# A change to a kernel

A Trainium2 kernel in raw Bass. Each change is traced through the code before it is run; then its result is given, and at the end why.

## The inputs

From the reference program:

~~~python
kernel_name = 'mk_dlrm_tower_d1_rec_r8_01dc1e'
~~~

The reference program's inputs, by name, type and shape:

~~~text
dense_ctx: float32 [1024, 16]
ids: int32 [1024, 32]
tbl_0: float32 [125000, 16]
tbl_1: float32 [1250, 16]
tbl_2: float32 [1000, 16]
tbl_3: float32 [125000, 16]
tbl_4: float32 [125000, 16]
tbl_5: float32 [1250, 16]
tbl_6: float32 [12500, 16]
tbl_7: float32 [1250, 16]
tbl_8: float32 [1000, 16]
tbl_9: float32 [1000, 16]
tbl_10: float32 [1250, 16]
tbl_11: float32 [125000, 16]
tbl_12: float32 [1250, 16]
tbl_13: float32 [12500, 16]
tbl_14: float32 [1250, 16]
tbl_15: float32 [1250, 16]
tbl_16: float32 [1000, 16]
tbl_17: float32 [1000, 16]
tbl_18: float32 [12500, 16]
tbl_19: float32 [125000, 16]
tbl_20: float32 [125000, 16]
tbl_21: float32 [1250, 16]
tbl_22: float32 [125000, 16]
tbl_23: float32 [125000, 16]
tbl_24: float32 [12500, 16]
tbl_25: float32 [125000, 16]
tbl_26: float32 [125000, 16]
tbl_27: float32 [125000, 16]
tbl_28: float32 [12500, 16]
tbl_29: float32 [125000, 16]
tbl_30: float32 [12500, 16]
tbl_31: float32 [1000, 16]
W_top1: float32 [272, 512]
b_top1: float32 [512]
W_top2: float32 [512, 256]
b_top2: float32 [256]
W_top3: float32 [256, 1]
L0_rec_W0: float32 [128, 1024]
L0_rec_b0: float32 [128]
L0_rec_W1: float32 [128, 2048]
L0_rec_b1: float32 [128]
L0_rec_W2: float32 [128, 2048]
L0_rec_b2: float32 [128]
~~~

## The kernel

This version passes the check below. Parts that the changes do not touch are left out, as marked.

~~~python
from contextlib import ExitStack
import concourse.bass as bass
from concourse import mybir
ALU = mybir.AluOpType
AXIS = mybir.AxisListType
ACT = mybir.ActivationFunctionType
F32 = mybir.dt.float32
F32R = mybir.dt.float32r
I32 = mybir.dt.int32
U32 = mybir.dt.uint32
P = 128
FIELDS = 32
EMBED = 16
HALF = 64
QUAD = 4
COLS = QUAD * P
TILES_PER_BLOCK = EMBED // QUAD
ITEM = 2
GROUP = 4
CHUNKS = FIELDS * HALF // P
GROUPS = CHUNKS // GROUP
ITEMS = CHUNKS // ITEM
XROWS = FIELDS + FIELDS // 2
# ... lines 24 to 29 left out
TOP1, TOP2 = 512, 256
def number(t):
    return TILES_PER_BLOCK * t[0] + t[1]
# ... lines 33 to 36 left out
TAIL = (0, -1)
SLOT = [(1, 0), (1, 1), (2, 0), (1, 2), (2, 1), (1, 3), (0, 0), (2, 2), TAIL, (1, 4), (0, 1),
        (2, 3), (1, 5), (2, 4), (1, 6), (2, 5), (1, 7), (2, 6), (2, 7)]
EARLY = {-1: [TAIL, (0, 0), (0, 1)],
         0: [(1, 0), (1, 1), (0, 0), (1, 2), TAIL, (1, 3), (0, 1), (1, 4), (1, 5), (1, 6), (1, 7)]}
TURN_AFTER = {-1: (0, 1), 0: (1, 4)}
START = 2
WHOLE, BY_POOL, BY_DVE = range(3)
SPLIT = (BY_POOL, BY_DVE)
# ... lines 46 to 54 left out
def kind_of(item, last):
    if item[0] < 2 or item == WHOLE2:
        return WHOLE
    return BY_DVE if last and item in LAST_BY_DVE else BY_POOL
# ... lines 59 to 66 left out
def of_kind(items, kind, last=False):
    return [x for x in items if x != TAIL and kind_of(x, last) == kind]
class Plan:
    def __init__(self, tiles):
        self.tiles = tiles
        self.steady = [len(of_kind(SLOT, kind)) for kind in (WHOLE, *SPLIT)]
        assert all(TILES_PER_BLOCK * n % ring == 0 for n, ring in zip(self.steady, RING))
    def items(self, s):
        return slot_items(number(s), self.tiles) if isinstance(s[0], int) else SLOT
    def is_last(self, s):
        return isinstance(s[0], int) and number(s) == self.tiles
    def kind(self, s, item):
        return kind_of(item, self.is_last(s))
    def before(self, kind, n):
        return sum(len(of_kind(slot_items(m, self.tiles), kind)) for m in range(-1, n))
    def rank(self, s, item):
        return of_kind(self.items(s), self.kind(s, item), self.is_last(s)).index(item)
    def entry(self, s, item):
        kind = self.kind(s, item)
        if isinstance(s[0], int):
            return self.before(kind, number(s)) + self.rank(s, item)
        return TILES_PER_BLOCK * self.steady[kind] * s[0] + self.before(kind, s[1]) + self.rank(s, item)
    def place(self, s, item, ring):
        kind = self.kind(s, item)
        if isinstance(s[0], int):
            return self.entry(s, item) % ring[kind]
        return (self.before(kind, s[1]) + self.rank(s, item)) % ring[kind]
def dlrm_tower(nc, dense_ctx, ids, tables, w_top1, b_top1, w_top2, b_top2, w_top3,
# ... lines 95 to 97 left out
    TILES = BLOCKS * TILES_PER_BLOCK
    assert len(tables) == FIELDS
    plan = Plan(TILES)
    LAST0, LAST1, LAST2 = (0, GROUP // ITEM - 1), (1, ITEMS - 1), (2, ITEMS - 1)
    with ExitStack() as ctx:
        def sb(name, shape, dt=F32):
            return ctx.enter_context(nc.sbuf_tensor(name, shape, dt))
        def sb_at(name, shape, dt=F32):
            size = BYTES
            for n in shape[1:]:
                size *= n
            tensor = sb(name, shape, dt)
            return tensor, nc.sbuf_base - size
        def over(name, shape, dt, address):
            return nc.alloc_sbuf_tensor_at(name, shape, dt, offset=address)
        def ps(name, shape):
            return ctx.enter_context(nc.psum_tensor(name, shape, F32))
        def sem(name):
            return ctx.enter_context(nc.semaphore(name))
# ... lines 117 to 124 left out
        wt_dense_parts = sb("wt_dense_parts", [P, TOP1], F32R)
        ident = sb("ident", [P, P])
        bias0 = sb("bias0", [P, 1])
        bias1 = sb("bias1", [P, 1])
        bias_kept = sb("bias_kept", [P, 1])
        bias_last = sb("bias_last", [P, 1])
        neg_last = sb("neg_last", [P, 1])
        last_tiles = sb("last_tiles", [P, 1])
        bt1 = sb("bt1", [P, TOP1 // P])
        bt2 = sb("bt2", [P, TOP2 // P])
        ids_sb = sb("ids_sb", [P, BLOCKS, FIELDS], I32)
        ids_now = sb("ids_now", [P, FIELDS], I32)
        emb, emb_at = sb_at("emb", [P, FIELDS, EMBED])
        looked_up = sb("looked_up", [P, FIELDS, EMBED])
# ... lines 139 to 145 stand in the diff
        tail_high, tail_high_at = sb_at("tail_high", [P, COLS], F32R)
        tail_parts, tail_parts_at = sb_at("tail_parts", [P, COLS], F32R)
        high = [None] + [[sb(f"high{kind}{r}", [P, ITEM, COLS], F32R) for r in range(RING[kind])]
                         for kind in SPLIT]
        unsplit, low = [None], [None]
        for kind in SPLIT:
            unsplit.append([])
            low.append([])
            for r in range(RING[kind]):
                raw, raw_at = sb_at(f"unsplit{kind}{r}", [P, ITEM, COLS])
                unsplit[kind].append(raw)
                low[kind].append(over(f"low{kind}{r}", [P, ITEM, COLS], F32R, raw_at))
        kept = [sb(f"kept{p}", [P, COLS]) for p in range(KEPT)]
        acc_kept = sb("acc_kept", [P, COLS])
        acc_last = sb("acc_last", [P, COLS])
        z_kept, z_kept_at = sb_at("z_kept", [P, batch])
# ... lines 162 to 168 stand in the diff
        wt1_high = over("wt1_high", WT, F32R, shifted_at + 2 * TOP1 * BYTES)
        wt2 = over("wt2", WT, F32, emb_at)
        wt2_low = over("wt2_low", WT, F32R, emb_at)
        wt2_high = over("wt2_high", WT, F32R, four_times_at)
        hidden1 = over("hidden1", [P, 2 * TOP1 // P, TOP1], F32, spread_at[0])
        hidden1_low = over("hidden1_low", [P, 2 * TOP1 // P, TOP1], F32R, spread_at[0])
        hidden1_high = over("hidden1_high", [P, 2 * TOP1 // P, TOP1], F32R, spread_at[0] + 2 * TOP1 // P * TOP1 * BYTES)
        y0 = ps("y0", [P, COLS])
        y1 = ps("y1", [P, COLS])
        y2 = [ps(f"y2_{p}", [P, COLS]) for p in range(2)]
        h0 = [ps(f"h0_{p}", [P, COLS]) for p in range(2)]
        h1 = ps("h1", [P, COLS])
        xT = ps("xT", [P, COLS])
        prep = [bank[:, :].rearrange("p (a b) -> p a b", b=P) for bank in y2]
        s_ids = sem("s_ids")
        s_w0 = sem("s_w0")
        s_w1 = sem("s_w1")
        s_w2 = sem("s_w2")
        s_ordered = sem("s_ordered")
        s_dense = sem("s_dense")
        s_biases = sem("s_biases")
        s_wt1 = sem("s_wt1")
# ... lines 191 to 197 stand in the diff
        s_turned = sem("s_turned")
        s_stored = sem("s_stored")
        s_w_high = sem("s_w_high")
        s_tail_w = sem("s_tail_w")
        s_clear = sem("s_clear")
        s_denseT = sem("s_denseT")
        s_dense_high = sem("s_dense_high")
        s_dense_parts = sem("s_dense_parts")
        s_now = sem("s_now")
        s_block = sem("s_block")
        s_looked = sem("s_looked")
        s_emb = sem("s_emb")
        s_four = sem("s_four")
        s_xT = sem("s_xT")
        s_xrows = sem("s_xrows")
        s_xcols = sem("s_xcols")
        s_unwrapped = sem("s_unwrapped")
        s_rotated = sem("s_rotated")
# ... lines 216 to 228 stand in the diff
        s_h0 = sem("s_h0")
        s_h1 = sem("s_h1")
        s_kept0 = sem("s_kept0")
        s_kept1 = sem("s_kept1")
        s_sum_kept = sem("s_sum_kept")
        s_sum2 = sem("s_sum2")
        s_z = sem("s_z")
        s_top_high = sem("s_top_high")
        s_top_low = sem("s_top_low")
        s_hidden_low = sem("s_hidden_low")
        s_top = sem("s_top")
        s_relu = sem("s_relu")
        s_row = sem("s_row")
        s_out = sem("s_out")
        flat = lambda ap: ap.rearrange("p a b -> p (a b)")
        w1_raw = flat(spread[0][:, 0:6, :])
        w2_raw = flat(spread[0][:, 6:12, :])
        w0_raw = flat(spread[0][:, 12:14, :])
        w0_wide = flat(spread[1][:, 9:13, :])
        w0_dist = flat(spread[0][:, 14:16, :])
        w_turned = [flat(prod[r][:, :, :]) for r in range(4)]
        dense_wide = flat(spread[1][:, 0:2, :]).rearrange("p (n c) -> p n c", c=P)
# ... lines 251 to 259 stand in the diff
                     (2, 0, 0): xT, (2, 0, 1): y0, (2, 1, 0): xT, (2, 1, 1): y0,
                     (3, 0, 0): y2[0], (3, 1, 0): y2[1]}
        PREP_GROUPS = 2 + 2 * GROUPS
        block = ctx.enter_context(nc.Block())
        @block.sync
        def _(sp):
            sp.dma_start(ids_sb[:, :, :], ids.rearrange("(n p) f -> p n f", p=P)).then_inc(s_ids, 16)
            sp.dma_start(w0_raw, w0[:, :]).then_inc(s_w0, 16)
            ALL, MORE = FIELDS * HALF, (CHUNKS + WRAP - FIELDS) * HALF
            for to, of in ((slice(0, ALL), slice(0, ALL)), (slice(ALL, ALL + MORE), slice(0, MORE))):
                sp.dma_start(w1_raw[0:HALF, to], w1[HALF:P, of]).then_inc(s_w1, 16)
                sp.dma_start(w1_raw[HALF:P, to], w1[0:HALF, of]).then_inc(s_w1, 16)
            for to, of in ((slice(0, ALL), slice(0, ALL)), (slice(ALL, ALL + MORE), slice(0, MORE))):
                sp.dma_start(w2_raw[:, to], w2[:, of]).then_inc(s_w2, 16)
            for to, of in ((bias0[HALF:P, :], b0[HALF:P]), (bias1[0:HALF, :], b1[HALF:P]),
                           (bias_kept[0:HALF, :], b0[0:HALF]), (bias_kept[HALF:P, :], b1[0:HALF]),
                           (bias_last[:, :], b2)):
                sp.dma_start(to, of.rearrange("(p a) -> p a", a=1)).then_inc(s_biases, 16)
            def store_x(t):
                sp.wait_ge(s_xrows, number(t) + 1)
                sp.dma_start(xcols[number(t)], xrows[:, :]).then_inc(s_xcols, 16)
            def load_shifted(t):
                x = xcols[number(t)]
# ... lines 283 to 294 stand in the diff
                if not (isinstance(t[0], int) and number(t) < 2):
                    item = (2, GROUP // ITEM * (g + 1) - 1)
                    sp.wait_ge(s_made[plan.kind(after(t, -1), item)], plan.entry(after(t, -1), item) + 1)
                sp.dma_start(spread[k % 2][:, GROUP * g:GROUP * (g + 1), :],
                             bass.AP(x.tensor, x.offset + GROUP * g * COLS,
                                     [[2 * COLS, P // RUN], [0, RUN], [1, GROUP * COLS]])
                             ).then_inc(s_spread[k % 2][g], 16)
            def load_factors(t):
                store_x(t)
                load_shifted(t)
                load_spread(after(t, -1), GROUPS - 1)
                for g in range(GROUPS - 1):
                    load_spread(t, g)
            sp.wait_ge(s_clear, 2)
            for a in range(P // COPY):
                lanes = slice(COPY * a, COPY * a + DENSE)
                sp.dma_start(dense_wide[:, :, lanes], dense_ctx.rearrange("(n p) c -> p n c", p=P)).then_inc(s_dense, 16)
                sp.dma_start(wt_dense[lanes, :], w_top1[2 * P:2 * P + DENSE, :]).then_inc(s_dense, 16)
            sp.dma_start(wt3[:, :], w_top3.rearrange("(c p) n -> p (c n)", p=P), allow_slow_non_contiguous=True).then_inc(s_top_b, 16)
            sp.dma_start(bt1[:, :], b_top1.rearrange("(c p) -> p c", p=P), allow_slow_non_contiguous=True).then_inc(s_top_b, 16)
            sp.dma_start(bt2[:, :], b_top2.rearrange("(c p) -> p c", p=P), allow_slow_non_contiguous=True).then_inc(s_top_b, 16)
            sp.wait_ge(s_stored, PREP_GROUPS)
            store_x((0, 0))
            sp.wait_ge(s_xcols, 16)
# ... lines 319 to 322 left out
            sp.wait_ge(s_dense_parts, 1)
            sp.wait_ge(s_first, 2 * len(FIRST_ORDER))
            sp.wait_ge(s_xcols, 16 * 2)
# ... lines 326 to 333 left out
            with sp.Fori(0, BLOCKS - 1) as i:
# ... lines 335 to 338 left out
            sp.wait_ge(s_made[WHOLE], plan.entry((BLOCKS - 1, TILES_PER_BLOCK - 2), LAST0) + 1)
            sp.dma_start(wt1[:, :].rearrange("p (c n) -> p c n", n=TOP1),
                         w_top1[0:2 * P, :].rearrange("(c p) n -> p c n", p=P)).then_inc(s_wt1, 16)
            sp.wait_ge(s_four, TILES)
            sp.dma_start(wt2[:, :].rearrange("p (c n) -> p c n", n=TOP2),
                         w_top2.rearrange("(c p) n -> p c n", p=P)).then_inc(s_wt2, 16)
            for n in range(2):
                sp.wait_ge(s_row, n + 1)
                sp.dma_start(out.rearrange("b a -> a b")[:, TOP1 * n:TOP1 * (n + 1)],
                             y_rows[n][0:1, :]).then_inc(s_out, 16)
            sp.wait_ge(s_out, 32)
        @block.gpsimd
        def _(pool):
            pool.memset(ident[:, :], 0.0).then_inc(s_ones, 1)
# ... lines 353 to 359 stand in the diff
                pool.wait_ge(s_now, b + 1)
                pool.sem_inc(s_block, 1)
            def begin(b):
                pool.wait_ge(s_looked, 16 * FIELDS * b)
                pool.wait_ge(s_emb, b)
                next_ids(b)
            def look_up(f):
                pool.indirect_dma_start(
                    out=looked_up[:, f, :], out_offset=None, in_=tables[f][:, :],
                    in_offset=bass.IndirectOffsetOnAxis(ap=ids_now[:, f:f + 1].bitcast(U32), axis=0),
                ).then_inc(s_looked, 16)
            def split_low(s, item):
                e, kind = plan.entry(s, item), BY_POOL
                pool.wait_ge(s_high[kind], e + 1)
                r = plan.place(s, item, RING)
                pool.tensor_tensor(low[kind][r][:, :, :], unsplit[kind][r][:, :, :],
                                   high[kind][r][:, :, :].bitcast(F32), ALU.subtract).then_inc(s_low[kind], 1)
# ... lines 377 to 383 stand in the diff
                b = s[0] + (s[1] + 2) // TILES_PER_BLOCK + 1
                left = list(range(FIELDS // TILES_PER_BLOCK)) if not isinstance(b, int) or b < BLOCKS else []
                items = plan.items(s)
                mine = of_kind(items, BY_POOL, plan.is_last(s))
                def look_up_some(count):
                    for _ in range(count):
                        if left:
                            look_up(FIELDS // TILES_PER_BLOCK * quarter + left.pop(0))
                look_up_some(LOOKUPS_FIRST[quarter > 0])
                for n, item in enumerate(mine):
                    split_low(s, item)
                    if TAIL in items and item == (2, 2):
# ... lines 396 to 421 left out
        def _(pe):
# ... lines 423 to 428 left out
            def turn_dense():
                pe.wait_ge(s_dense, 16 * 2 * P // COPY)
                for b in range(BLOCKS):
                    last = pe.transpose((y0, y1)[b // GROUP][:, P * (b % GROUP):P * (b % GROUP + 1)], dense_wide[:, b, :],
# ... lines 433 to 435 left out
            pe.wait_ge(s_sym, 10)
            turn(0, GROUP, P, lambda c: w0_dist[:, P * c:P * (c + 1)])
            turn(1, 1, P, lambda c: w0_dist[:, P * GROUP:P * (GROUP + 1)])
            for g in range(2 * GROUPS):
                if g == GROUPS:
                    turn_dense()
                pe.wait_ge(s_ordered, g // 2 + 1)
                if g >= GROUPS:
                    for _ in range(IDLE_TURNS):
                        pe.transpose(xT[:, 0:P], ident[:, :], ident[:, :])
                turn(2 + g, GROUP, P, lambda c: w_turned[g // 2][:, P * (GROUP * (g % 2) + c):P * (GROUP * (g % 2) + c + 1)])
            pe.wait_ge(s_stored, PREP_GROUPS)
            with pe.Fori(0, IDLE_LOOPS):
                for _ in range(IDLE_TURNS):
                    pe.transpose(xT[:, 0:P], ident[:, :], ident[:, :])
            def turn_x(t):
                pe.wait_ge(s_four, number(t) + 1)
# ... lines 453 to 458 stand in the diff
                last.then_inc(s_xT, 1)
            def accumulator(s, layer):
                return y2[(s[1] - 1) % 2] if layer == 2 else (y0, y1)[layer]
            def begin_layer(s, layer):
                if layer == 0:
                    pe.wait_ge(s_kept0, number(s) + 1)
                elif layer == 1:
                    pe.wait_ge(s_kept1, number(s))
                elif not isinstance(s[0], int) or number(s) >= 2:
                    pe.wait_ge(s_sum2, number(s) - 2 + 1)
            def multiply(s, item):
# ... lines 470 to 473 left out
                e, kind = plan.entry(s, item), plan.kind(s, item)
                if kind == WHOLE:
                    z = prod[plan.place(s, item, RING)]
# ... lines 477 to 479 left out
                        last = pe.matmul(y[:, :], w, z[:, c, :], start=(n == 0 and c == 0),
                                         stop=(item in (LAST0, LAST1) and c == ITEM - 1))
                    last.then_inc(s_used[kind], 1)
                else:
                    z = high[kind][plan.place(s, item, RING)]
                    pe.wait_ge(s_high[kind], e + 1)
                    for c in range(ITEM):
                        for w in (w2T_high, w2T_low):
                            pe.matmul(y[:, :], w[:, ITEM * n + c, :], z[:, c, :],
                                      start=(n == 0 and c == 0 and w is w2T_high), stop=False)
            def multiply_low(s, item):
# ... lines 491 to 496 stand in the diff
                z = low[kind][plan.place(s, item, RING)]
                pe.wait_ge(s_low[kind], plan.entry(s, item) + 1)
                for c in range(ITEM):
                    last = pe.matmul(accumulator(s, layer)[:, :], w2T_high[:, ITEM * n + c, :],
                                     z[:, c, :], start=False, stop=(item == LAST2 and c == ITEM - 1))
                last.then_inc(s_used[kind], 1)
            def slot(s, between={}):
                items = plan.items(s)
                nxt = after(s, 2)
                turn_after = (2, 4) if (2, 4) in items else TURN_AFTER.get(number(s))
                waiting = None
                for item in items:
                    if item != TAIL:
# ... lines 510 to 512 left out
                    waiting = item if item == TAIL or plan.kind(s, item) != WHOLE else None
                    if item in between:
                        first_unit(between[item])
                    if item == turn_after and (not isinstance(s[0], int) or number(nxt) < TILES):
# ... lines 517 to 520 left out
                if waiting:
                    multiply_low(s, waiting)
            turn_x((0, 0))
            pe.wait_ge(s_dense_parts, 1)
            def turn_rotated(t, n, c):
                pe.wait_ge(s_rotated, len(FIRST_ORDER) * t + n + 1)
                for e in range(QUAD):
                    last = pe.transpose(first_shifted[t][c][:, P * e:P * (e + 1)], rotated[t][c][:, P * e:P * (e + 1)],
                                        ident[:, :])
                last.then_inc(s_first, 1)
            for n, c in enumerate(FIRST_ORDER):
# ... lines 532 to 538 stand in the diff
            with pe.Fori(0, BLOCKS - 1) as i:
                for k in range(START, START + TILES_PER_BLOCK):
                    slot((i, k))
            def three_passes(y, w_high, w_low, z_high, z_low, start=False, stop=False):
                pe.matmul(y, w_high, z_high, start=start, stop=False)
                pe.matmul(y, w_low, z_high, start=False, stop=False)
                return pe.matmul(y, w_high, z_low, start=False, stop=stop)
            def top1(unit, col):
                _, n, m = unit
                rows = slice(TOP1 * n, TOP1 * (n + 1))
                cols = slice(TOP1 * col + P * m, TOP1 * col + P * (m + 1))
                return three_passes(unit_bank[unit][:, :], wt1_high[:, cols], wt1_low[:, cols],
                                    z_high[n][col][:, :], z_low[col][:, rows], stop=(col == 1))
            def top1_dense(unit):
                _, n, m = unit
                pe.matmul(unit_bank[unit][:, :], wt_dense_parts[:, P * m:P * (m + 1)],
                          dense_parts[:, TOP1 * n:TOP1 * (n + 1)], start=True, stop=False)
            def top2(unit):
                _, n, m = unit
                pe.wait_ge(s_hidden_low, TOP1 // P * (n + 1))
# ... lines 559 to 561 left out
                for c in range(TOP1 // P):
                    cols = slice(TOP2 * c + P * m, TOP2 * c + P * (m + 1))
                    of = TOP1 // P * n + c
                    last = three_passes(unit_bank[unit][:, :], wt2_high[:, cols], wt2_low[:, cols],
                                        hidden1_high[:, of, :], hidden1_low[:, of, :],
                                        start=(c == 0), stop=(c == TOP1 // P - 1))
                last.then_inc(s_top, 1)
            def top3(unit):
                _, n, _ = unit
# ... lines 571 to 588 left out
            pe.wait_ge(s_made[plan.kind((BLOCKS - 1, TILES_PER_BLOCK), LAST2)],
                       plan.entry((BLOCKS - 1, TILES_PER_BLOCK), LAST2) + 1)
# ... lines 591 to 607 left out
        @block.scalar
        def _(act):
            TOP_HIGH_AFTER = {(TILES - 1, (2, 2)): (0, 1), (TILES - 1, (2, 3)): (2,), (TILES - 1, (2, 4)): (3,),
                              (TILES, (2, 4)): (4,)}
            RELU_AFTER = {(TILES, (2, 3)): (1, 0, 0), (TILES, (2, 5)): (1, 0, 1), (TILES, (2, 7)): (1, 0, 2)}
            for r, (raw, s_w, landed) in enumerate(((w1_raw, s_w1, 64), (w1_raw, s_w1, 64), (w2_raw, s_w2, 32), (w2_raw, s_w2, 32))):
                act.wait_ge(s_w, landed)
                for half in range(2):
                    first = (2 * GROUP * (r % 2) + CHUNKS * half) * HALF
                    last = act.copy(w_turned[r].rearrange("p (c h i j) -> p h c i j", h=2, i=HALF // RUN, j=RUN)[:, half],
                                    bass.AP(raw.tensor, raw.offset + first,
# ... lines 619 to 625 stand in the diff
            act.wait_ge(s_dense, 16 * 2 * P // COPY)
            act.copy(wt_dense_parts[:, :], wt_dense).then_inc(s_dense_high, 1)
            def take_rows(t):
                b = t[0] + t[1] // TILES_PER_BLOCK
                act.wait_ge(s_looked, 16 * FIELDS * (b + 1))
                act.copy(emb[:, :, :], looked_up[:, :, :]).then_inc(s_emb, 1)
            def repeat_fields(t):
                q = t[1] % TILES_PER_BLOCK
                act.wait_ge(s_emb, t[0] + t[1] // TILES_PER_BLOCK + 1)
                act.wait_ge(s_xT, number(t))
                act.copy(four_times[:, :, :, :],
                         emb[:, :, QUAD * q:QUAD * (q + 1)].rearrange("p f e -> p e f").unsqueeze(2).to_broadcast(
                             [P, QUAD, GROUP, FIELDS])).then_inc(s_four, 1)
            def take_x(t):
# ... lines 640 to 645 stand in the diff
                    last = act.activation(h[to, :], y[lanes, :], ACT.Relu, bias=bias[lanes, :])
                last.then_inc(s_h, 1)
            def keep(t, y, half, s_kept):
                lanes = slice(half * HALF, half * HALF + HALF)
                act.activation(kept[t[1] % KEPT][lanes, :], y[lanes, :], ACT.Relu,
                               bias=bias_kept[lanes, :]).then_inc(s_kept, 1)
            def split_high(s, item):
                e, kind = plan.entry(s, item), plan.kind(s, item)
                act.wait_ge(s_made[kind], e + 1)
                r = plan.place(s, item, RING)
                act.copy(high[kind][r][:, :, :], unsplit[kind][r][:, :, :]).then_inc(s_high[kind], 1)
            def next_h0(s):
                act.wait_ge(s_used[WHOLE], plan.entry(s, LAST0) + 1)
                go_on(h0[(s[1] + 1) % 2], y0, 1, bias0, s_h0)
                if not isinstance(s[0], int) or number(s) >= 2:
                    act.wait_ge(s_sum_kept, number(s) - 1)
                keep(after(s, 1), y0, 0, s_kept0)
            def slot(s):
                items = plan.items(s)
                nxt = after(s, 2)
                more = not isinstance(s[0], int) or number(nxt) < TILES
                ready_after = (2, 2) if (2, 2) in items else (0, 0)
# ... lines 668 to 679 stand in the diff
                            top_high(part)
                    if isinstance(s[0], int) and (number(s), item) in RELU_AFTER:
                        if item == (2, 3):
                            act.wait_ge(s_top_b, 3 * 16)
                        relu(RELU_AFTER[number(s), item])
                    if more and item == x_after:
                        take_x(nxt)
                    if item == h0_after and LAST0 in items:
                        next_h0(s)
                    if more and item == ready_after:
                        if nxt[1] % TILES_PER_BLOCK == 0:
# ... lines 691 to 696 left out
                if LAST1 in items:
                    act.wait_ge(s_used[WHOLE], plan.entry(s, LAST1) + 1)
                    if LAST2 in items:
                        act.wait_ge(s_made[plan.kind(s, LAST2)], plan.entry(s, LAST2) + 1)
                    go_on(h1, y1, 0, bias1, s_h1)
                    keep(s, y1, 1, s_kept1)
            def top_high(part):
                n, col = part // 4, part % 4 % 2
                if part in (0, 1, 4):
                    act.wait_ge(s_tail_used, TILES)
                if part in (0, 1):
                    copy = act.copy(z_high[0][col][:, :], (z_kept, z_last)[col][:, 0:TOP1])
                elif part == 2:
                    act.wait_ge(s_wt1, 16)
                    copy = act.copy(wt1_high[:, :], wt1[:, :])
                elif part == 3:
# ... lines 713 to 715 left out
                    copy = act.copy(wt2_high[:, :], wt2[:, :])
                else:
                    act.wait_ge(s_z, 2 * BLOCKS + col)
                    copy = act.copy(z_high[1][col][:, :], (z_kept, z_last)[col][:, TOP1:2 * TOP1])
                copy.then_inc(s_top_high, 1)
            def relu(unit):
                layer, n, m = unit
                act.wait_ge(s_top, units_to(unit))
                bank = unit_bank[unit][:, :]
                if layer == 1:
                    of = TOP1 // P * n + m
                    act.activation(hidden1[:, of, :], bank, ACT.Relu, bias=bt1[:, m:m + 1])
                    act.activation(hidden1_high[:, of, :], bank, ACT.Relu, bias=bt1[:, m:m + 1]).then_inc(s_relu, 1)
                else:
                    act.activation(prod[2 * n + m][:, 0, :], bank, ACT.Relu, bias=bt2[:, m:m + 1]).then_inc(s_relu, 1)
            take_rows((0, 0))
            repeat_fields((0, 0))
            take_x((0, 0))
# ... lines 734 to 744 stand in the diff
                slot((0, k))
            with act.Fori(0, BLOCKS - 1) as i:
                for k in range(START, START + TILES_PER_BLOCK):
                    slot((i, k))
            for k in range(START, TILES_PER_BLOCK + 1):
                slot((BLOCKS - 1, k))
            relu((1, 0, 3))
            top_high(5)
            for unit in UNITS[UNITS.index((1, 0, 3)) + 1:]:
                if unit[0] < 3:
                    relu(unit)
        @block.vector
        def _(dve):
            dve.memset(dense_wide, 0.0).then_inc(s_clear, 1)
            dve.memset(wt_dense, 0.0).then_inc(s_clear, 1)
            wide = w0_wide.rearrange("p (f g) -> p f g", g=2 * FIELDS)
            raw = w0_raw.rearrange("p (f g) -> p f g", g=FIELDS)
            dve.wait_ge(s_w0, 16)
            for n in range(2):
                dve.tensor_tensor(wide[:, :, FIELDS * n:FIELDS * (n + 1)], raw, raw.rearrange("p f g -> p g f"),
                                  ALU.add).then_inc(s_sym, 1)
            dve.wait_ge(s_sym, 2)
# ... lines 767 to 781 stand in the diff
            dve.tensor_copy(w0_dist[:, FIELDS * (H + 1):FIELDS * (H + GROUP)].rearrange("p (a f) -> p a f", f=FIELDS),
                            once.unsqueeze(1).to_broadcast([P, GROUP - 1, FIELDS])).then_inc(s_sym, 1)
            homes = [w0T[:, :, :], w0T_tail[:, :]]
            homes += [w1T[:, GROUP * g:GROUP * (g + 1), :] for g in range(GROUPS)]
            homes += [w2T_high[:, GROUP * g:GROUP * (g + 1), :] for g in range(GROUPS)]
            lows = {2 + GROUPS + g: w2T_low[:, GROUP * g:GROUP * (g + 1), :] for g in range(GROUPS)}
            def dense_low():
                dve.wait_ge(s_dense_high, 1)
                for lanes in (slice(COPY, 2 * COPY), slice(3 * COPY, P)):
                    for n, bank in enumerate((y0, y1)):
                        rows = slice(TOP1 * n, TOP1 * (n + 1))
                        dve.tensor_tensor(dense_parts[lanes, rows], bank[lanes, :], dense_parts[lanes, rows].bitcast(F32),
                                          ALU.subtract)
                dve.tensor_tensor(wt_dense_parts[HALF:P, :], wt_dense[HALF:P, :], wt_dense_parts[HALF:P, :].bitcast(F32),
                                  ALU.subtract).then_inc(s_dense_parts, 1)
            for n, home in enumerate(homes):
# ... lines 798 to 809 left out
                elif n in lows:
# ... lines 811 to 819 left out
            dve.tensor_scalar(neg_last[:, :], bias_last[:, :], -1.0, None, ALU.mult).then_inc(s_neg, 1)
            dve.tensor_scalar(last_tiles[:, :], bias_last[:, :], float(TILES_PER_BLOCK), None, ALU.mult).then_inc(s_neg, 1)
            dve.wait_ge(s_neg, 2)
            dve.wait_ge(s_stored, PREP_GROUPS)
            dve.sem_inc(s_sum2, 1)
            dve.sem_inc(s_z, 1)
            def rotate(t):
                unwrapped_rows = unwrapped[t].rearrange("p (e w) -> p e w", w=XROWS)
                for to, fields in ((slice(0, FIELDS), FIELDS), (slice(FIELDS, XROWS), XROWS - FIELDS)):
                    dve.tensor_copy(unwrapped_rows[:, :, to], emb[:, 0:fields, QUAD * t:QUAD * (t + 1)].rearrange(
                        "p f e -> p e f")).then_inc(s_unwrapped, 1)
# ... lines 831 to 854 stand in the diff
                    if n == 0:
                        dve.wait_ge(s_h0, number(t) + 1)
                    if n % (GROUP // ITEM) == 0:
                        dve.wait_ge(s_spread[t[1] % 2][n // (GROUP // ITEM)], 16 * uses_of_parity(t))
                if item == (2, 0):
                    dve.wait_ge(s_h1, number(t) + 1)
                e, kind = plan.entry(s, item), plan.kind(s, item)
                if not isinstance(e, int) or e >= RING[kind]:
                    dve.wait_ge(s_used[kind], e - RING[kind] + 1)
                r = plan.place(s, item, RING)
                z = prod[r][:, :, :] if kind == WHOLE else unsplit[kind][r][:, :, :]
                dve.tensor_tensor(z, x[:, ITEM * n:ITEM * (n + 1), :],
                                  b[:, :].unsqueeze(1).to_broadcast([P, ITEM, COLS]), ALU.mult).then_inc(s_made[kind], 1)
            def split_low(s, item):
                e, kind = plan.entry(s, item), BY_DVE
                dve.wait_ge(s_high[kind], e + 1)
                r = plan.place(s, item, RING)
                dve.tensor_tensor(low[kind][r][:, :, :], unsplit[kind][r][:, :, :],
                                  high[kind][r][:, :, :].bitcast(F32), ALU.subtract).then_inc(s_low[kind], 1)
            def first_of_block(t, col):
# ... lines 875 to 877 left out
                if not isinstance(b, int) or b > 0:
# ... lines 879 to 889 left out
            def add_last(t):
                dve.wait_ge(s_used[plan.kind(after(t, 1), LAST2)], plan.entry(after(t, 1), LAST2) + 1)
                y = y2[t[1] % 2]
# ... lines 893 to 899 left out
            def fold(acc, z, t):
                b = t[0] + t[1] // TILES_PER_BLOCK
                dve.tensor_reduce(z[:, bass.ds(P * b, P)], acc[:, :].rearrange("p (e b) -> p b e", b=P),
# ... lines 903 to 914 left out
            def top_low(part):
# ... lines 916 to 920 left out
                else:
                    rows = slice(TOP1 * n, TOP1 * (n + 1))
                    dve.tensor_tensor(z_low[col][:, rows], (z_kept, z_last)[col][:, rows],
                                      z_high[n][col][:, :].bitcast(F32), ALU.subtract).then_inc(s_top_low, 1)
            def hidden_low(unit):
                _, n, m = unit
                dve.wait_ge(s_relu, units_to(unit, (1, 2)))
                of = TOP1 // P * n + m
                dve.tensor_tensor(hidden1_low[:, of, :], hidden1[:, of, :], hidden1_high[:, of, :].bitcast(F32),
                                  ALU.subtract).then_inc(s_hidden_low, 1)
            def slot(s):
# ... lines 932 to 938 stand in the diff
                    waiting = item if mine else None
                    if s[1] >= START and item == ADD_KEPT_AFTER:
                        add_kept(after(s, -2))
                    if s[1] >= START and item == FOLD_KEPT_AFTER:
                        fold_kept(after(s, -2))
                    if plan.is_last(s) and item == (2, 0):
                        add_kept(after(s, -2))
                    if plan.is_last(s) and item == (2, 3):
                        add_kept(after(s, -1))
                        fold_kept(after(s, -1))
                    if item == (2, 3) and s[1] >= START:
                        add_last(after(s, -2))
                    if isinstance(s[0], int) and (number(s), item) in TOP_LOW_AFTER:
                        for part in TOP_LOW_AFTER[number(s), item]:
                            top_low(part)
                    if isinstance(s[0], int) and (number(s), item) in HIDDEN_AFTER:
# ... lines 955 to 974 left out
            for m in range(TOP1 // P):
# ... lines 976 to 980 left out
def kernel(**inputs):
# ... lines 982 to 993 left out
    xcols = nc.dram_tensor("xcols", (tiles, XROWS, COLS), F32, kind="Internal").ap()
# ... lines 995 to 1000 left out
~~~

## The check

Each version is built for the chip and then run in the instruction-level simulator with its race detector on. The run must end, and the outputs must be finite and agree with the reference within bounds. A version can fail by a data race, a semaphore race, a deadlock, NaN or inf, wrong values, a read of memory that it has not written, or a refusal by the build. The simulator fills memory that was never written with NaN and refuses most reads of bytes that still belong to an earlier tile.

## Change 1, to the kernel above

~~~diff
--- before.py
+++ after.py
@@ -139,7 +139,7 @@
         four_times, four_times_at = sb_at("four_times", [P, QUAD, GROUP, FIELDS])
         xrows = sb("xrows", [XROWS, COLS])
         shifted, shifted_at = sb_at("shifted", [P, GROUP, COLS])
-        shifted_tail, shifted_tail_at = sb_at("shifted_tail", [P, COLS])
+        _, spare_at = sb_at("spare", [P, COLS])
         spread, spread_at = zip(*[sb_at(f"spread{p}", [P, CHUNKS, COLS]) for p in range(2)])
         prod = [sb(f"prod{r}", [P, ITEM, COLS]) for r in range(RING[WHOLE])]
         tail, tail_at = sb_at("tail", [P, COLS])
@@ -162,7 +162,7 @@
         z_last, z_last_at = sb_at("z_last", [P, batch])
         z_low = [over("z_kept_low", [P, batch], F32R, z_kept_at), over("z_last_low", [P, batch], F32R, z_last_at)]
         z_high = [[over("z_high00", [P, TOP1], F32R, tail_at), over("z_high01", [P, TOP1], F32R, tail_high_at)],
-                  [over("z_high10", [P, TOP1], F32R, tail_parts_at), over("z_high11", [P, TOP1], F32R, shifted_tail_at)]]
+                  [over("z_high10", [P, TOP1], F32R, tail_parts_at), over("z_high11", [P, TOP1], F32R, spare_at)]]
         WT = [P, 2 * TOP1]
         wt1 = over("wt1", WT, F32, shifted_at)
         wt1_low = over("wt1_low", WT, F32R, shifted_at)
@@ -191,7 +191,6 @@
         s_wt2 = sem("s_wt2")
         s_top_b = sem("s_top_b")
         s_ones = sem("s_ones")
-        s_zero = sem("s_zero")
         s_ident = sem("s_ident")
         s_neg = sem("s_neg")
         s_sym = sem("s_sym")
@@ -216,13 +215,12 @@
         s_first = sem("s_first")
         s_first_rows = sem("s_first_rows")
         s_shifted = sem("s_shifted")
-        s_shifted_tail = sem("s_shifted_tail")
         s_spread = [[sem(f"s_spread{p}{g}") for g in range(GROUPS)] for p in range(2)]
         s_made = [sem(f"s_made{kind}") for kind in (WHOLE, *SPLIT)]
         s_high = [None] + [sem(f"s_high{kind}") for kind in SPLIT]
         s_low = [None] + [sem(f"s_low{kind}") for kind in SPLIT]
         s_used = [sem(f"s_used{kind}") for kind in (WHOLE, *SPLIT)]
-        s_tail = sem("s_tail")
+        s_tail_square = sem("s_tail_square")
         s_tail_high = sem("s_tail_high")
         s_tail_low = sem("s_tail_low")
         s_tail_used = sem("s_tail_used")
@@ -251,9 +249,9 @@
         wt_dense = spread[1][:, 2, :]
         FIRST_AT = (3, 9)
         unwrapped = [flat(spread[1][:, n:n + 1, :])[:, 0:QUAD * XROWS] for n in FIRST_AT]
-        rotated = [[spread[1][:, n + 1 + c, :] for c in range(GROUP + 1)] for n in FIRST_AT]
-        first_shifted = [[y1, y2[0], y2[1], h1, h0[1]], [y2[1], h1, h0[1], y2[0], y2[0]]]
-        FIRST_ORDER = [GROUP, 0, 1, 2, 3]
+        rotated = [[spread[1][:, n + 1 + c, :] for c in range(GROUP)] for n in FIRST_AT]
+        first_shifted = [[y1, y2[0], y2[1], h1], [y2[1], h1, h0[1], y2[0]]]
+        FIRST_ORDER = [0, 1, 2, 3]
         y_rows = [acc_kept, acc_last]
         unit_bank = {(1, 0, 0): y0, (1, 0, 1): y1, (1, 0, 2): h0[0], (1, 0, 3): h0[1],
                      (1, 1, 0): y1, (1, 1, 1): h0[0], (1, 1, 2): h0[1], (1, 1, 3): h1,
@@ -283,12 +281,9 @@
                 sp.wait_ge(s_xcols, 16 * (number(t) + 1))
                 for j in range(GROUP):
                     sp.dma_start(shifted[FIELDS * j:FIELDS * (j + 1), :, :],
-                                 bass.AP(x.tensor, x.offset + GROUP * j * COLS,
+                                 bass.AP(x.tensor, x.offset + (GROUP * j + 1) * COLS,
                                          [[COLS, FIELDS], [1, GROUP * COLS]])
                                  ).then_inc(s_shifted, 16)
-                for j in range(GROUP):
-                    sp.dma_start(shifted_tail[FIELDS * j:FIELDS * (j + 1), :],
-                                 x[FIELDS // 2:XROWS, :]).then_inc(s_shifted_tail, 16)
             def load_spread(t, g):
                 x = xcols[number(t)]
                 k = t[1]
@@ -353,7 +348,6 @@
             pool.wait_ge(s_ones, 1)
             pool.affine_select(out=ident[:, :], in_=ident[:, :], compare_op=ALU.not_equal, fill=1.0,
                                base=0, pattern=[[-1, P]], channel_multiplier=1).then_inc(s_ident, 1)
-            pool.memset(tail_high[:, :].bitcast(F32), 0.0).then_inc(s_zero, 1)
             pool.wait_ge(s_ids, 16)
             def next_ids(b):
                 pool.tensor_copy(ids_now[:, :], ids_sb[:, bass.ds(b, 1), :]).then_inc(s_now, 1)
@@ -377,7 +371,7 @@
             def split_tail(s):
                 pool.wait_ge(s_tail_high, number(s) + 2)
                 pool.wait_ge(s_tail_used, number(s) + 1)
-                pool.tensor_tensor(tail_parts[:, :], tail[:, :], tail_high[:, :].bitcast(F32),
+                pool.tensor_tensor(tail_parts[HALF:P, :], tail[HALF:P, :], tail_high[HALF:P, :].bitcast(F32),
                                    ALU.subtract).then_inc(s_tail_low, 1)
             def slot(s):
                 quarter = (s[1] + 2) % TILES_PER_BLOCK
@@ -453,6 +447,7 @@
                 if not (isinstance(t[0], int) and number(t) == 0):
                     pe.wait_ge(s_xrows, number(t))
                     pe.wait_ge(s_made[WHOLE], plan.entry(after(t, -2), LAST0) + 1)
+                    pe.wait_ge(s_tail_square, number(t))
                 for e in range(QUAD):
                     last = pe.transpose(xT[:, P * e:P * (e + 1)],
                                         four_times[:, e, :, :].rearrange("p a f -> p (a f)"), ident[:, :])
@@ -491,6 +486,7 @@
                 layer, n = item
                 if item == TAIL:
                     pe.wait_ge(s_tail_low, number(s) + 2)
+                    pe.wait_ge(s_tail_square, number(s) + 2)
                     pe.matmul(y0[:, :], w0T_tail[:, :], tail_parts[:, :], start=False, stop=False).then_inc(s_tail_used, 1)
                     return
                 kind = plan.kind(s, item)
@@ -532,7 +528,7 @@
                 turn_rotated(0, n, c)
             slot((0, -1))
             for n, c in enumerate(FIRST_ORDER):
-                pe.wait_ge(s_first_rows, len(FIRST_ORDER) + (1 if c == 3 else 0))
+                pe.wait_ge(s_first_rows, len(FIRST_ORDER))
                 turn_rotated(1, n, c)
             for k in range(START):
                 slot((0, k))
@@ -619,7 +615,6 @@
                                             [list(raw.ap[0]), [HALF, 2 * GROUP], [2 * HALF + RUN, HALF // RUN], [1, RUN]]))
                 last.then_inc(s_ordered, 1)
             act.wait_ge(s_biases, 5 * 16)
-            act.wait_ge(s_zero, 1)
             act.wait_ge(s_denseT, 1)
             for n, bank in enumerate((y0, y1)):
                 act.copy(dense_parts[:, TOP1 * n:TOP1 * (n + 1)], bank[:, :])
@@ -640,6 +635,11 @@
                 act.wait_ge(s_xT, number(t) + 1)
                 act.wait_ge(s_xcols, 16 * number(t))
                 act.copy(xrows[:, :], xT[0:XROWS, :]).then_inc(s_xrows, 1)
+                act.wait_ge(s_tail_low, number(t))
+                act.activation(tail_high[HALF:P, :], xT[HALF:P, :], ACT.Square)
+                act.activation(tail[HALF:P, :], xT[HALF:P, :], ACT.Square).then_inc(s_tail_high, 1)
+                act.wait_ge(s_tail_used, number(t))
+                act.activation(tail_parts[0:HALF, :], xT[0:HALF, :], ACT.Square).then_inc(s_tail_square, 1)
             def go_on(h, y, half, bias, s_h):
                 lanes = slice(half * HALF, half * HALF + HALF)
                 for to in (slice(0, HALF), slice(HALF, P)):
@@ -668,12 +668,7 @@
                 h0_after = (2, 4) if (2, 4) in items else None
                 x_after = (2, 5) if (2, 5) in items else None
                 for item in items:
-                    if item == TAIL:
-                        act.wait_ge(s_tail, number(s) + 2)
-                        act.wait_ge(s_tail_low, number(s) + 1)
-                        act.copy(tail[0:HALF, :].bitcast(F32R), tail[0:HALF, :])
-                        act.copy(tail_high[HALF:P, :], tail[HALF:P, :]).then_inc(s_tail_high, 1)
-                    elif plan.kind(s, item) != WHOLE:
+                    if item != TAIL and plan.kind(s, item) != WHOLE:
                         split_high(s, item)
                     if isinstance(s[0], int) and (number(s), item) in TOP_HIGH_AFTER:
                         for part in TOP_HIGH_AFTER[number(s), item]:
@@ -734,11 +729,10 @@
             def take_first(t):
                 for n, c in enumerate(FIRST_ORDER):
                     act.wait_ge(s_first, len(FIRST_ORDER) * t + n + 1)
-                    act.copy(shifted_tail[:, :] if c == GROUP else shifted[:, c, :], first_shifted[t][c][:, :]).then_inc(
+                    act.copy(shifted[:, c, :], first_shifted[t][c][:, :]).then_inc(
                         s_first_rows, 1)
             take_first(0)
             slot((0, -1))
-            act.wait_ge(s_tail, 1)
             act.wait_ge(s_made[WHOLE], GROUP // ITEM)
             take_first(1)
             for k in range(START):
@@ -767,15 +761,16 @@
             def diagonal(ap, width, start, count):
                 return bass.AP(ap.tensor, ap.offset + start, [list(ap.ap[0]), [width + 1, count]])
             H = FIELDS // 2
-            for a in range(GROUP):
+            for a in reversed(range(GROUP)):
                 dve.tensor_copy(w0_dist[:, P * a:P * (a + 1)].rearrange("p (j f) -> p j f", f=FIELDS),
-                                bass.AP(w0_wide.tensor, w0_wide.offset + a,
+                                bass.AP(w0_wide.tensor, w0_wide.offset + a + 1,
                                         [list(w0_wide.ap[0]), [GROUP, GROUP], [2 * FIELDS + 1, FIELDS]])).then_inc(s_sym, 1)
             dve.wait_ge(s_sym, 3)
-            dve.tensor_copy(w0_dist[:, 0:FIELDS], diagonal(w0_raw, FIELDS, 0, FIELDS)).then_inc(s_sym, 1)
-            dve.tensor_copy(w0_dist[:, FIELDS * H:FIELDS * H + H],
+            dve.tensor_copy(w0_dist[:, FIELDS * H:FIELDS * (H + 1)],
+                            diagonal(w0_raw, FIELDS, 0, FIELDS)).then_inc(s_sym, 1)
+            dve.tensor_copy(w0_dist[:, FIELDS * (H - 1):FIELDS * (H - 1) + H],
                             diagonal(w0_raw, FIELDS, H, H)).then_inc(s_sym, 1)
-            dve.tensor_copy(w0_dist[:, FIELDS * H + H:FIELDS * (H + 1)],
+            dve.tensor_copy(w0_dist[:, FIELDS * (H - 1) + H:FIELDS * H],
                             diagonal(w0_raw, FIELDS, H * FIELDS, H)).then_inc(s_sym, 1)
             dve.wait_ge(s_sym, 9)
             once = w0_dist[:, FIELDS * H:FIELDS * (H + 1)]
@@ -831,24 +826,18 @@
                 dve.wait_ge(s_unwrapped, 2 * (t + 1))
                 for c in FIRST_ORDER:
                     dve.tensor_copy(rotated[t][c].rearrange("p (e a f) -> p e a f", a=GROUP, f=FIELDS),
-                                    bass.AP(unwrapped[t].tensor, unwrapped[t].offset + (c if c < GROUP else FIELDS // 2),
-                                            [list(unwrapped[t].ap[0]), [XROWS, QUAD],
-                                             [GROUP if c < GROUP else 0, GROUP], [1, FIELDS]])).then_inc(s_rotated, 1)
+                                    bass.AP(unwrapped[t].tensor, unwrapped[t].offset + c + 1,
+                                            [list(unwrapped[t].ap[0]), [XROWS, QUAD], [GROUP, GROUP], [1, FIELDS]])).then_inc(s_rotated, 1)
             def multiply(s, item):
                 layer, n = item
                 t = after(s, {0: 1, 1: 0, 2: -1}[layer])
                 if isinstance(s[0], int) and number(s) < 1 and layer == 0:
-                    dve.wait_ge(s_first_rows, len(FIRST_ORDER) * number(t) + {TAIL: 1, (0, 0): 3, (0, 1): 5}[item])
+                    dve.wait_ge(s_first_rows, len(FIRST_ORDER) * number(t) + {(0, 0): 2, (0, 1): 4}[item])
                 elif item == (0, 0):
                     dve.wait_ge(s_shifted, 16 * GROUP * (number(t) - 1))
                 if item == (0, 0):
                     dve.wait_ge(s_xT, number(t) + 1)
-                if item == TAIL:
-                    if not isinstance(t[0], int) or number(t) > 1:
-                        dve.wait_ge(s_shifted_tail, 16 * GROUP * (number(t) - 1))
-                    dve.wait_ge(s_tail_low, number(t))
-                    dve.tensor_tensor(tail[:, :], shifted_tail[:, :], xT[:, :], ALU.mult).then_inc(s_tail, 1)
-                    return
+                    dve.wait_ge(s_tail_square, number(t) + 1)
                 x = shifted if layer == 0 else spread[t[1] % 2]
                 b = (xT, h0[t[1] % 2], h1)[layer]
                 if layer == 1:
@@ -932,7 +921,9 @@
                 waiting = None
                 items = plan.items(s)
                 for item in items:
-                    mine = item != TAIL and plan.kind(s, item) == BY_DVE
+                    if item == TAIL:
+                        continue
+                    mine = plan.kind(s, item) == BY_DVE
                     multiply(s, item)
                     if waiting:
                         split_low(s, waiting)
~~~

### Trace

1. The hunks in order.
- `shifted_tail` becomes an unnamed `spare` of the same shape, and `z_high11` is placed over it.
- `s_zero`, `s_shifted_tail` and `s_tail` go; `s_tail_square` arrives.
- `rotated`, `first_shifted` and `FIRST_ORDER` drop from five entries to four.
- sync: `shifted` loads start one row later, and the tail loads go.
- gpsimd: the memset of `tail_high` goes; `split_tail` works on lanes 64..127 only.
- tensor: `turn_x` waits on `s_tail_square`, as does the TAIL matmul; the `c == 3` extra wait goes.
- scalar: `take_x` gains three Square activations; the TAIL branch and two waits go; `take_first` fills only `shifted`.
- vector: `w0_dist` is rebuilt for distances 1..16 plus 0; `rotate` starts at c+1; TAIL is skipped; (0,0) waits on `s_tail_square`.

2. Is the weight layout consistent with the data? Chunk a, block j takes `w0_wide.offset + a + 1` with steps 4 and 65, so its distance is 4j+a+1, covering 1..16. The largest offset is 4+12+65*31 = 2031, below 2048. Distance 16 is a=3, j=3, columns 384+96 = 480 = 32*(H-1), where the two H diagonals now go. Each pair at distance 16 occurs twice, so raw entries are right. The square's weights are the raw main diagonal at 512 = 32*H, which is chunk 4, the tail; `once` reads that block and repeats it three times. This agrees.

3. Can the full a=3 copy overwrite the corrected diagonal? With `reversed`, a=3 is the first copy and brings `s_sym` from 2 to 3. `dve.wait_ge(s_sym, 3)` precedes the diagonals. Later copies a=2,1,0 touch columns 0..383 only. Increments go 6, 7, 8, 9, then 10, matching the waits of 9 and of PE's 10. Closed.

4. Shifted data. The DMA reads rows 4j+1+f+c; the last is 12+1+31+3 = 47, inside XROWS = 48. Partition 32j+f, chunk c holds field (f+4j+c+1) mod 32, since `xT[0:XROWS]` wraps. `rotate` starts at c+1 and ends at column 4+12+31 = 47 of 48. Both paths agree with step 2.

5. First-tile counts. `s_first` now reaches 8, and sync's `2 * len(FIRST_ORDER)` is 8. The vector waits are 2 and 4 for tile 0, then 6 and 8 for tile 1; (0,0) reads chunks 0 and 1, (0,1) reads 2 and 3. `take_first` fills them in order 0,1,2,3.
For tile 1 the banks are y2[1], h1, h0[1], y2[0], all distinct, so no transpose needs an earlier tile 1 read to finish. Waiting for `s_first_rows` 4 covers all tile 0 reads. ACT's rewriting of `shifted` follows `s_made[WHOLE]` 2, both tile 0 reads. The removed `s_tail` wait only protected `shifted_tail`, which is gone.

6. Does the tail keep its value? Formerly lanes 0..63 of `tail_parts` were the rounded product minus zero, and lanes 64..127 the product minus its rounded part. Now ACT writes `tail_parts[0:HALF]` as Square into F32R. `tail_high[HALF:P]` is the rounded square, `tail[HALF:P]` the fp32 square, and Pool subtracts those lanes. All 128 lanes have a writer; nothing reads `tail_high[0:HALF]` as a tail any more, so the missing memset leaves no unwritten read. ACT reads PSUM and writes SBUF, both legal. Pool touches SBUF only. The Trainium skill's ScalarE page lists Square as an activation function with a table budget of 1 ULP.

7. Hazards on `tail` and `tail_high`. `take_x(t)` waits `s_tail_low >= t`, so Pool has finished tiles 0..t-1. Its second Square carries `s_tail_high`, making it t+1; ACT is strict FIFO, and the first Square is in front of it. Pool in slot s=t-1 waits `s_tail_high >= t+1`. For t=0 the waits are zero and pass; for t=5 they require 5 completed splits. Ordered both ways.

8. Hazards on `tail_parts`. ACT waits `s_tail_used >= t` before lanes 0..63; Pool waits `number(s)+1 = t` before lanes 64..127. The halves are disjoint. PE waits `s_tail_low >= t+1` and `s_tail_square >= t+1`, so both writers have completed before the matmul reads.

9. PSUM bank xT. Could ACT's Squares overlap DVE's read in (0,0)? DVE waits `s_tail_square >= number(t)+1`, whose increment is on the last of them; (0,1) follows on the queue. Could PE overwrite xT under the Squares? `turn_x(t)` waits `s_tail_square >= t`, and `s_made[WHOLE]` of slot t-2's LAST0 covers the DVE readers. No two engines meet in that bank.

10. Can the new waits in `take_x` form a cycle? Steady slot s: ACT reaches `take_x(s+2)` at (2,5). It needs `s_tail_low` s+2 and `s_tail_used` s+2, both from tile s+1's tail in slot s. The high part of that tile was made in slot s-1. Pool's TAIL condition is at (2,2), whose `split_high` ACT has issued earlier. PE performs TAIL's low product next to (1,4), ahead of `turn_x` at (2,4). `turn_x(s+2)` needs `s_tail_square` s+2, given in slot s-1. No edge points back.

11. First slots. `take_x(0)` waits for nothing from the tail. In slot -1 Pool needs `s_tail_high` 1, and PE does TAIL with (0,0), before `turn_x(1)` at (0,1), which needs `s_tail_square` 1. The `take_x` call for early slots and Pool's early `split_tail` are in left-out lines. Wherever ACT calls `take_x(1)`, it already requires `s_xT` 2, and PE gives that after TAIL's matmul; so the new waits are met by then. Slot 0 is alike: TAIL's low product comes with (1,3), before the turn at (1,4). The last call is for tile TILES-1 in slot TILES-3.

12. Does skipping TAIL on the vector engine lose a `split_low`? `waiting` is set only for BY_DVE items, which need the last slot. Were TAIL in such a slot, the wait would move to the next item, not vanish. The values of `ADD_KEPT_AFTER` and `FOLD_KEPT_AFTER` are left out; the verdict does not lean on them.

13. WAR on `shifted`: no direct wait is in `load_shifted`. It waits `s_xcols` 16(t+1), which needs `s_xrows`, `s_xT`, then `turn_x(t)`, which waited for tile t-1's (0,1). Closed.

14. Ending overlays. Parts 0, 1 and 4 wait `s_tail_used >= TILES`, so the last tail matmul has run, and Pool's read with it. `z_high11` over `spare` meets no other user. The size is unchanged, so space is too.

15. Weighing: the algebra, coverage and order all close. The riskiest new access is ACT's write of `tail_parts[0:HALF]`, closed by `act.wait_ge(s_tail_used, number(t))` on one side and PE's `pe.wait_ge(s_tail_square, number(s) + 2)` on the other. The forecast is a pass, with residual doubt in the left-out lines.

Verdict before the run: it passes the check (chance of passing: 87 in 100).

### Result

The version failed with a data race.

~~~text
RaceCondition: Serialization hazard (Pool instruction with Q7 core 4 reading SBUF partitions 64-79 then Pool instruction with Q7 core 0 reading SBUF partitions 64-79): the earlier instruction completes at semaphore $124 >= 576 and engine Pool has only waited for $124 >= 512 when the current instruction issues; two Q7 cores both reading, or both writing, the same 16 SBUF partitions at the same time can corrupt data and hang the Pool engine (seen on trn2 hardware). Make the Pool engine wait for the earlier instruction's completion before it issues the current one.
Earlier instruction:
I-530 :  PL DMACopy out=[dt.float32@looked_up_set+48:[[512, 128], [1, 16]]] in=[dt.float32@in_tbl_3_set:[[16, 125000], [1, 16]], dt.uint32@ids_now_set+3:[[32, 128], [1, 1]], R[Pool_last_index_528]] queue=qPoolDynamic mode=Copy oob_is_err=True cce_op=AluOpType.bypass single_packet=False ant_dge_precooked=False  update:S[s_looked]+=16
Current instruction:
I-533 :  PL TensorTensor wait:S[s_tail_used]>=0 out=[dt.float32r@tail_parts_set+32768:[[512, 64], [1, 512]]] in=[dt.float32@tail_set+32768:[[512, 64], [1, 512]], dt.float32@tail_high_set+32768:[[512, 64], [1, 512]]] op=AluOpType.subtract  update:S[s_tail_low]++1
~~~

## Trying a fix

The message sets a look-up DMA, I-530, whose Q7 core 4 reads partitions 64-79, against `split_tail`'s subtract, I-533, whose core 0 reads the same partitions. Pool cores are counted from the operand's start, and the change made that `tail[HALF:P, :]`, so core 0 is on partition 64. The earlier DMA needs `s_looked` 576 = 16 * 36, the fourth look-up of the second block; Pool had waited for 512 = 16 * 32. The current instruction's own wait, `s_tail_used` 0, concerns the matmul only. A wait on `s_looked` would leave the same conflict with the other Pool instructions around the subtract. The repair must start the subtract at partition 0 again: lanes 0..63 need the rounded square in `tail` and zeros in `tail_high`. No other printed Pool compute instruction starts above partition 0.

~~~diff
--- before.py
+++ after.py
@@ -192,4 +192,5 @@
         s_top_b = sem("s_top_b")
         s_ones = sem("s_ones")
+        s_zero = sem("s_zero")
         s_ident = sem("s_ident")
         s_neg = sem("s_neg")
@@ -349,4 +350,5 @@
             pool.affine_select(out=ident[:, :], in_=ident[:, :], compare_op=ALU.not_equal, fill=1.0,
                                base=0, pattern=[[-1, P]], channel_multiplier=1).then_inc(s_ident, 1)
+            pool.memset(tail_high[:, :].bitcast(F32), 0.0).then_inc(s_zero, 1)
             pool.wait_ge(s_ids, 16)
             def next_ids(b):
@@ -371,6 +373,7 @@
             def split_tail(s):
                 pool.wait_ge(s_tail_high, number(s) + 2)
+                pool.wait_ge(s_tail_square, number(s) + 2)
                 pool.wait_ge(s_tail_used, number(s) + 1)
-                pool.tensor_tensor(tail_parts[HALF:P, :], tail[HALF:P, :], tail_high[HALF:P, :].bitcast(F32),
+                pool.tensor_tensor(tail_parts[:, :], tail[:, :], tail_high[:, :].bitcast(F32),
                                    ALU.subtract).then_inc(s_tail_low, 1)
             def slot(s):
@@ -616,4 +619,5 @@
                 last.then_inc(s_ordered, 1)
             act.wait_ge(s_biases, 5 * 16)
+            act.wait_ge(s_zero, 1)
             act.wait_ge(s_denseT, 1)
             for n, bank in enumerate((y0, y1)):
@@ -639,6 +643,5 @@
                 act.activation(tail_high[HALF:P, :], xT[HALF:P, :], ACT.Square)
                 act.activation(tail[HALF:P, :], xT[HALF:P, :], ACT.Square).then_inc(s_tail_high, 1)
-                act.wait_ge(s_tail_used, number(t))
-                act.activation(tail_parts[0:HALF, :], xT[0:HALF, :], ACT.Square).then_inc(s_tail_square, 1)
+                act.activation(tail[0:HALF, :].bitcast(F32R), xT[0:HALF, :], ACT.Square).then_inc(s_tail_square, 1)
             def go_on(h, y, half, bias, s_h):
                 lanes = slice(half * HALF, half * HALF + HALF)
~~~

The subtract covers 128 lanes from partition 0, so each core stays on its own partitions. `s_tail_square` number(s) + 2 tells Pool that lanes 0..63 of `tail` are written; ACT rewrites them only after `s_tail_low`. The memset reaches Pool through `s_zero` and `s_tail_high`. One semaphore returns where the change had saved two net, and no SBUF is added. The main doubt is a later fault that the first stop hid, perhaps in left-out lines. Chance of passing: 86 in 100.

The patched version passed the check.

The pass confirms that a subtract starting at partition 0 clears the hazard; the patched version was not run on a chip. The patch cures the fault. It gives up ACT's direct write of `tail_parts[0:HALF]`, the half-width subtract and the removal of `s_zero` with its memset, and keeps the squares and the loss of `shifted_tail`. PE's TAIL wait on `s_tail_square` is now implied by `s_tail_low`. No hunk was tested alone. The try's "must" is too strong: the message's own repair, a Pool wait for completion, would also do, provided that it covered every unfinished earlier Pool instruction in conflict with the subtract, and that a later one in conflict waited for the subtract.

## Why change 1 failed

The deciding rule comes from the message and the settled core count: in a Pool compute instruction the cores are counted from the operand's start partition, and two Q7 cores must not both read, or both write, the same 16 partitions at once. Before the change all operands of `split_tail` started at partition 0, so look-up and subtract gave each 16 partitions to the same core. A chip can be harmed too: the message says that the hazard was seen on trn2 hardware.

The trace in hindsight. Step 6 stopped short. It closed the new Pool instruction with "Pool touches SBUF only", and step 8 then checked only bytes: "The halves are disjoint." Neither asked which Q7 core serves which partitions, and no step set `split_tail` beside its neighbours on the Pool queue.

The printed code shows such neighbours, though the placement of the early `split_tail` call is in left-out lines. `slot` calls `look_up_some` before the splits, `look_up` reads `ids_now`, and its only printed completion wait on Pool is `pool.wait_ge(s_looked, 16 * FIELDS * b)` in `begin`. The diff line that brings in `HALF:P` is the only place where the change moved Pool compute operands off partition 0. The Trainium skill's GPSIMD page also warns that consecutive Pool instructions are no barrier between cores.

The arithmetic of steps 2 to 5 and the semaphore values of steps 7 to 9 recount correctly. Step 15 is false where it says that "the algebra, coverage and order all close" and where it names ACT's write of `tail_parts[0:HALF]` as the riskiest new access. Its forecast of a pass rested on order between engines and left out order between cores inside Pool.

To carry over. When a change moves the start partition of a Pool compute operand, recount which Q7 core reads and which writes each 16 partitions. Check it against every earlier Pool instruction, indirect DMAs included, that Pool has not waited for, and against the later ones that are issued before it is known to be complete.
